# A change to a kernel

A Trainium2 kernel in Tile for eight cores. Each change is traced through the code before it is run; then its result is given, and at the end why.

## The inputs

From the reference program:

~~~python
kernel_name = 'mk_prb_d1_jaxref_r4_564115'
~~~

The reference program's inputs, by name, type and shape, before any split over the cores:

~~~text
L0_attn_x: bfloat16 [8, 1024, 256]
L0_attn_Wq: bfloat16 [256, 256]
L0_attn_bq: bfloat16 [256]
L0_attn_Wk: bfloat16 [256, 256]
L0_attn_bk: bfloat16 [256]
L0_attn_Wv: bfloat16 [256, 256]
L0_attn_bv: bfloat16 [256]
L0_attn_Wo: bfloat16 [256, 256]
L0_attn_bo: bfloat16 [256]
L0_attn_g1: bfloat16 [256]
L0_attn_b1: bfloat16 [256]
L0_attn_W1: bfloat16 [256, 1024]
L0_attn_c1: bfloat16 [1024]
L0_attn_W2: bfloat16 [1024, 256]
L0_attn_c2: bfloat16 [256]
L0_attn_g2: bfloat16 [256]
L0_attn_b2: bfloat16 [256]
L0_ffn_gate_w: bfloat16 [8, 256]
L0_ffn_expert_w: bfloat16 [8, 256, 256]
~~~

## The kernel

This version passes the check below. Parts that the changes do not touch are left out, as marked.

~~~python
import ml_dtypes
import numpy as np
from concourse import bass, mybir
from concourse.libnrt import (
    PhysicalAddress,
    get_dma_mask_from_physical,
    logical_to_physical_core_id,
)
BF = mybir.dt.bfloat16
F32 = mybir.dt.float32
I32 = mybir.dt.int32
U32 = mybir.dt.uint32
ALU = mybir.AluOpType
ACTF = mybir.ActivationFunctionType
AX = mybir.AxisListType
S, D, H, HD, FFN, E, NT = 1024, 256, 16, 16, 1024, 8, 8
WIN = 160
PAD = 64
EPS = 1e-5
RANGE = 60
PRO = (64, 0)
def input_shard_spec():
    return {"L0_attn_x": (("core_a", "core_b", "hbm"), None, None)}
def _tables(nc):
    p = np.arange(128)[:, None]
    c = np.arange(32)[None, :]
    first = np.zeros((128, 128), np.float32)
    first[0] = 1.0
    tab = np.concatenate(
        [
            np.eye(128),
            c >= p % 32,
            c <= p % 32,
            first,
            np.broadcast_to(E - np.arange(E), (128, E)),
            (p % 64) // 16 == np.arange(4)[None, :],
            p < np.arange(128)[None, :],
            np.ones((128, 128)),
            np.broadcast_to(128 * np.arange(8), (128, 8)),
            np.broadcast_to(128 * np.tril(np.ones((8, 8)), -1).reshape(-1), (128, 64)),
            np.broadcast_to(np.arange(16), (128, 16)),
        ],
        axis=1,
    )
    return nc.inline_tensor(tab.astype(ml_dtypes.bfloat16), name="tab")
def _band(nc):
    d = np.arange(640)[None, :] - 256 - np.arange(128)[:, None]
    return nc.inline_tensor(np.where(np.abs(d) <= 64, 0.0, -1e30).astype(np.float32), name="band")
def kernel(tc, ins, outs):
    nc = tc.nc
    out = outs[0]
    x = ins["L0_attn_x"]
    V, A, P, PE, SP = nc.vector, nc.scalar, nc.gpsimd, nc.tensor, nc.sync
    from contextlib import ExitStack
    es = ExitStack()
    with es:
        cp = es.enter_context(tc.sbuf_pool(name="const", bufs=1))
        wk = es.enter_context(tc.sbuf_pool(name="work", bufs=3))
        ps_s = es.enter_context(tc.psum_pool(name="ps_s", bufs=2))
        ps_m = es.enter_context(tc.psum_pool(name="ps_m", bufs=2))
        ps_av = es.enter_context(tc.psum_pool(name="ps_av", bufs=2))
        es.enter_context(tc.manual_schedule(engines={mybir.EngineType.Pool, mybir.EngineType.SP}))
        def ct(shape, dt, name):
            return cp.tile(shape, dt, name=name)
        def zero(eng, ap):
            eng.memset(ap.bitcast(F32), 0.0)
# ... lines 67 to 69 left out
        A.dma_start(out=tab[:], in_=_tables(nc)[:, :])
        for c in range(4):
            SP.dma_start(out=xt[:, 2 * c : 2 * c + 2, :], in_=xv[:, 2 * c : 2 * c + 2, :])
        def load_w(name, kt, n, eng):
            t = ct([128, kt, n], BF, name)
            eng.dma_start(out=t[:], in_=ins[name][:, :].rearrange("(k p) n -> p k n", p=128))
            return t
        ident = tab[:, 0:128]
        tri = tab[:, 128:192].rearrange("p (a c) -> p a c", a=2)
        firstrow = tab[:, 192:320]
# ... lines 80 to 86 left out
        Wq = load_w("L0_attn_Wq", 2, D, A)
        Wv = load_w("L0_attn_Wv", 2, D, SP)
        def load_pp(name, k):
            t = ct([128, k], BF, name + "_b")
            SP.dma_start(out=t[:], in_=ins[name][:].rearrange("(k p) -> p k", p=128))
            return t
        def load_bc(name):
            t = ct([128, D], BF, name + "_r")
            SP.dma_start(out=t[:], in_=ins[name][:].partition_broadcast(128))
            return t
        def load_row(name):
            t = ct([1, D], BF, name + "_r")
            SP.dma_start(out=t[:], in_=ins[name][:].unsqueeze(0))
            return t
        bqb = load_pp("L0_attn_bq", 2)
        Wo = load_w("L0_attn_Wo", 2, D, SP)
        bvb = load_pp("L0_attn_bv", 2)
        bo = load_row("L0_attn_bo")
        gw = ct([E, D], BF, "gw")
        SP.dma_start(out=gw[:], in_=ins["L0_ffn_gate_w"][:, :])
        ew = ct([128, E, 2, D], BF, "ew")
        ewv = ins["L0_ffn_expert_w"][:, :, :].rearrange("e (f p) h -> p e f h", p=128)
        for c in range(2):
            SP.dma_start(out=ew[:, 4 * c : 4 * c + 4], in_=ewv[:, 4 * c : 4 * c + 4])
        W1 = load_w("L0_attn_W1", 2, FFN, SP)
        b1b = load_pp("L0_attn_b1", 2)
        g1b = load_pp("L0_attn_g1", 2)
# ... lines 114 to 117 left out
        g2 = load_bc("L0_attn_g2")
        W2 = load_w("L0_attn_W2", 8, D, SP)
        kx = ct([128, 2, 2, 16, 4, 32], BF, "kx")
        vs = ct([128, 4, NT, 4, 17], BF, "vs")
        vbdf = [ct([128, 4352], BF, f"vbd{hf}") for hf in range(2)]
        vbd = [v[:].rearrange("p (i s t g d) -> p i s t g d", i=4, s=4, t=4, g=4) for v in vbdf]
        qT = ct([128, 2, S + 2 * PAD], BF, "qT")
        nhalf = ct([128, 8], F32, "nhalf")
        epst = ct([128, 1], F32, "epst")
# ... lines 127 to 132 left out
        es_at = ExitStack()
        atp = es_at.enter_context(tc.sbuf_pool(name="attn", bufs=1))
        NPT = 4
        PT = [atp.tile([128, 2, 4, 576], BF, name=f"PT{i}") for i in range(NPT)]
# ... lines 137 to 158 left out
        NJ = 15
        xs = nc.dram_tensor("xs", [NJ * 128, D], BF)
        ys = nc.dram_tensor("ys", [NJ * 128, D], BF)
        SP.dma_start(out=xs[:, :].rearrange("(j p) d -> p j d", p=128),
                     in_=wz[:, 0:D].unsqueeze(1).to_broadcast([128, NJ, D]))
        wps = ps_av.tile([128, 512], F32, name="av")
        for n in range(26):
            PE.matmul(wps[:], lhsT=wz[:, 0:128], rhs=wz[:], start=True, stop=True)
        mv0 = [wk.tile([128, 2, 2], F32, name=f"mv0{c}") for c in range(4)]
        sds = {}
        def ln0_stats(c):
            for j in range(2):
                st = wk.tile([128, 6], F32, name="st0")
                V.bn_stats(out=st[:], in_=xt[:, 2 * c + j, :])
                V.bn_aggr(out=mv0[c][:, j, :], in_=st[:])
            sds[c] = wk.tile([128, 2], F32, name="sd")
            A.activation(sds[c][:], mv0[c][:, :, 1], ACTF.Sqrt, bias=epst[:])
            if c == 3:
                A.activation(dummy[:, 2:4], sds[c][:], ACTF.Exp, scale=-1.0)
        def ln0_apply(c):
            V.reciprocal(out=mv0[c][:, :, 1], in_=sds[c][:])
            tp = ps_m.tile([128, 2, 256], BF, name="mm")
# ... lines 181 to 192 left out
        def proj(hf):
            cs = slice(512 * hf, 512 * hf + 512)
            for pt in range(2):
                pk = ps_s.tile([128, 2, 512], F32, name="s")
# ... lines 197 to 200 left out
                kT = wk.tile([128, 16, 32], BF, name="kT")
# ... lines 202 to 206 left out
        def vproj(t):
            pv = ps_av.tile([128, 4, 4, 16], F32, name="av")
            for k in range(2):
                PE.matmul(pv[:], lhsT=xnT[:, k, 128 * t : 128 * t + 128],
                          rhs=Wv[:, k, :].rearrange("p (g i d) -> p i g d", g=4, i=4),
                          start=k == 0, stop=k == 1)
            if t % 2:
                A.copy(vs[:, :, t, :, 0:16], pv[:])
            else:
                V.tensor_copy(vs[:, :, t, :, 0:16], pv[:])
        vdram = [nc.dram_tensor(f"vdram{hf}", [128, 1088], BF) for hf in range(2)]
        def vspread(hf):
            ts = slice(4 * hf, 4 * hf + 4)
            SP.dma_start(out=vdram[hf].rearrange("p (i t n) -> p i t n", i=4, t=4),
                         in_=vs[:, :, ts].rearrange("p i t g d -> p i t (g d)"))
            for i in range(4):
                SP.dma_start(
                    out=vbd[hf][32 * i : 32 * i + 32, i].rearrange("j s t g d -> j s (t g d)"),
                    in_=vdram[hf].rearrange("(s j) (i n) -> j i s n", s=4, i=4)[:, i])
# ... lines 226 to 230 left out
        xsb = ct([128, NJ, D], BF, "xsb")
        def gate_scores():
            gp = ps_m.tile([128, 2, E], BF, name="mm")
# ... lines 234 to 236 left out
            sc = ps_m.tile([128, NT, E], F32, name="mm")
# ... lines 238 to 241 left out
            scs = wk.tile([128, NT, E], F32, name="scs")
            V.tensor_copy(scs[:], sc[:])
            mx = wk.tile([128, NT], F32, name="mx")
            V.tensor_reduce(out=mx[:], in_=scs[:], axis=AX.X, op=ALU.max)
            eq = wk.tile([128, NT, E], F32, name="eq")
# ... lines 247 to 249 left out
            code = wk.tile([128, NT], F32, name="code")
            V.tensor_reduce(out=code[:], in_=eq[:], axis=AX.X, op=ALU.max)
            V.tensor_tensor(out=oh[:, 0:NT, :], in0=code[:].unsqueeze(2).to_broadcast([128, NT, E]), in1=eb, op=ALU.is_equal)
        def gate_sort():
            rk = ps_m.tile([128, NT + 1, E], F32, name="mm")
# ... lines 255 to 258 left out
            rks = wk.tile([128, NT + 1, E], F32, name="rks")
            V.tensor_copy(rks[:], rk[:])
            w = wk.tile([128, 16, E], F32, name="gw0")
            tl = wk.tile([128, E], F32, name="tl")
# ... lines 263 to 265 left out
            bs = wk.tile([128, E], F32, name="bs")
            V.tensor_tensor(out=w[:, 0:E, :], in0=below, in1=tl[:].unsqueeze(1).to_broadcast([128, E, E]), op=ALU.mult)
            V.tensor_reduce(out=bs[:], in_=w[:, 0:E, :], axis=AX.X, op=ALU.add)
            po = wk.tile([128, NT, E], F32, name="po")
            V.tensor_tensor(out=po[:], in0=rks[:, 0:NT, :], in1=bs[:].unsqueeze(1).to_broadcast([128, NT, E]), op=ALU.add)
            V.tensor_tensor(out=po[:], in0=po[:], in1=oh[:, 0:NT, :], op=ALU.mult)
            pos = wk.tile([128, NT], F32, name="pos")
# ... lines 273 to 282 left out
            en = wk.tile([1, E], F32, name="en")
# ... lines 284 to 287 left out
            te = wk.tile([1, 16], F32, name="te")
# ... lines 289 to 291 left out
        def load_sorted():
            for h in range(2):
                js = slice(8 * h, min(8 * h + 8, NJ))
                SP.dma_start(out=xsb[:, js, :], in_=xs[:, :].rearrange("(j p) d -> p j d", p=128)[:, js])
        weT = ct([128, E, 2, D], BF, "weT")
        xnb = ct([128, NT, D], BF, "xnb")
        base = ct([128, NT, D], BF, "base")
        c1f = ct([128, 8], F32, "c1f")
        W1g = ct([128, 2, FFN], BF, "W1g")
        dg1 = ct([128, 2, 128], BF, "dg1")
        def fold_wo():
            ro = wk.tile([128, D], BF, name="ro")
            rp = ps_m.tile([128, D], F32, name="mm")
            for k in range(2):
                PE.matmul(rp[:], lhsT=bvb[:, k : k + 1].to_broadcast([128, 128]), rhs=Wo[:, k, :],
                          start=k == 0, stop=False)
            PE.matmul(rp[:], lhsT=firstrow[0:1, :], rhs=bo[:], start=False, stop=True)
            A.copy(ro[:], rp[:])
            V.tensor_tensor(out=xnb[:], in0=xn[:], in1=ro[:].unsqueeze(1).to_broadcast([128, NT, D]), op=ALU.add)
        def fold_w1():
            c1p = ps_m.tile([128, 8], F32, name="mm")
            for f in range(8):
                for k in range(2):
                    PE.matmul(c1p[:, f : f + 1], lhsT=W1[:, k, 128 * f : 128 * f + 128], rhs=b1b[:, k : k + 1],
                              start=k == 0, stop=k == 1)
            V.tensor_tensor(out=c1f[:], in0=c1p[:], in1=c1[:], op=ALU.add)
            for k in range(2):
                V.tensor_scalar_mul(W1g[:, k, :], W1[:, k, :], g1[:, k : k + 1])
                V.tensor_scalar_mul(dg1[:, k, :], ident, g1[:, k : k + 1])
        def we_transpose(e):
            tp = ps_m.tile([128, 2, D], BF, name="mm")
            for k in range(2):
                for f in range(2):
                    PE.transpose(tp[:, k, 128 * f : 128 * f + 128], ew[:, e, f, 128 * k : 128 * k + 128], ident)
            if e % 2:
                A.copy(weT[:, e], tp[:])
            else:
                V.tensor_copy(weT[:, e], tp[:])
        def base_all():
            V.tensor_tensor(out=base[:], in0=xn[:], in1=xt[:], op=ALU.add)
            V.tensor_tensor(out=base[:], in0=base[:], in1=b2[:].unsqueeze(1).to_broadcast([128, NT, D]), op=ALU.add)
        n1T = ct([128, 2, S], BF, "n1T")
        rec = ct([128, NT, H], F32, "rec")
        obs, ots, us, mvs = {}, {}, {}, {}
        def pwin(tb, pr):
            return PT[tb % NPT][:, pr].rearrange("p g (k c) -> p g k c", c=288)[:, :, :, PRO[pr] : PRO[pr] + WIN]
        def scores(tb, pr, pt):
            v = pwin(tb, pr)
            sp = ps_s.tile([128, 2, 512], F32, name="s")
            for kk in range(2):
                kb = 4 * tb + 2 * pr + kk
                w0 = 32 * kb
                for rr in range(2):
                    PE.matmul(
                        sp[:, rr, WIN * kk : WIN * kk + WIN],
                        lhsT=kx[64 * rr : 64 * rr + 64, kb // 16, pt, kb % 16].rearrange("p i j -> p (i j)"),
                        rhs=qT[64 * rr : 64 * rr + 64, pt, w0 : w0 + WIN],
                        start=True, stop=True,
                    )
            A.activation(v[:, 2 * pt : 2 * pt + 2],
                         sp[:, :, 0 : 2 * WIN].rearrange("p r (k c) -> p r k c", c=WIN),
                         ACTF.Exp, scale=0.25)
        def mask(tb, pr):
            v = pwin(tb, pr)
            for a in range(2):
                V.tensor_tensor(
                    out=v[:, :, :, 128 * a : 128 * a + 32], in0=v[:, :, :, 128 * a : 128 * a + 32],
                    in1=tri[:, a, :].unsqueeze(1).unsqueeze(1).to_broadcast([128, 4, 2, 32]), op=ALU.mult)
        def attend(t, g, av):
            kbs = list(range(max(0, 4 * t - 2), min(31, 4 * t + 5) + 1))
            for n, kb in enumerate(kbs):
                tb, kk = kb // 4, kb % 4
                half = t - (tb - 1 if kk < 2 else tb)
                c0 = 256 * (kk % 2) + 128 * half
                PE.matmul(av[:, g], lhsT=PT[tb % NPT][:, kk // 2, g, c0 : c0 + 128],
                          rhs=vbd[kb // 16][:, :, kb % 4, kb // 4 % 4, g, :], start=n == 0, stop=n == len(kbs) - 1)
        def norm(t, av):
            avv = av[:].rearrange("p g i d -> p (g i) d")
            V.reciprocal(out=rec[:, t, :].unsqueeze(2), in_=avv[:, :, 16:17])
            obs[t] = wk.tile([128, H, HD], BF, name="ob")
            V.tensor_tensor(out=obs[t][:], in0=avv[:, :, 0:16],
                            in1=rec[:, t, :].unsqueeze(2).to_broadcast([128, H, HD]), op=ALU.mult)
        def o_transpose(t):
            tp = ps_m.tile([128, 2, 128], BF, name="mm")
            ob = obs[t][:].rearrange("p h d -> p (h d)")
            for k in range(2):
                PE.transpose(tp[:, k, :], ob[:, 128 * k : 128 * k + 128], ident)
            ots[t] = wk.tile([128, 2, 128], BF, name="OT")
            A.copy(ots[t][:], tp[:])
        def o_proj(t):
            pa = ps_m.tile([128, D], F32, name="mm")
            for k in range(2):
                PE.matmul(pa[:], lhsT=ots[t][:, k, :], rhs=Wo[:, k, :], start=k == 0, stop=k == 1)
            us[t] = wk.tile([128, D], F32, name="u")
            V.tensor_tensor(out=us[t][:], in0=pa[:], in1=xnb[:, t, :], op=ALU.add)
            st = wk.tile([128, 6], F32, name="st1")
            mvs[t] = wk.tile([128, 2], F32, name="mv1")
            V.bn_stats(out=st[:], in_=us[t][:])
            V.bn_aggr(out=mvs[t][:], in_=st[:])
            V.tensor_scalar_add(mvs[t][:, 1:2], mvs[t][:, 1:2], EPS)
            P.tensor_tensor(out=mvs[t][:, 1:2], in0=mvs[t][:, 1:2], in1=nhalf[:, 0:1], op=ALU.pow)
        n1s = {}
        def ln1(t):
            n1s[t] = wk.tile([128, D], BF, name="n1")
            V.tensor_scalar(out=n1s[t][:], in0=us[t][:], scalar1=mvs[t][:, 0:1], scalar2=mvs[t][:, 1:2],
                            op0=ALU.subtract, op1=ALU.mult)
        def n1_transpose(t):
            th = ps_m.tile([128, 2, 128], BF, name="mm")
            for k in range(2):
                PE.transpose(th[:, k, :], n1s[t][:, 128 * k : 128 * k + 128], ident)
            A.copy(n1T[:, :, 128 * t : 128 * t + 128], th[:])
        moe = ct([128, NT, D], BF, "moe")
        ysb = ct([128, NJ, D], BF, "ysb")
        xsTs = {}
        regs = []
        def load_experts():
            _, vals = nc.values_load_multi_w_load_instructions(
                tei[0:1, 0:NJ], engines=[mybir.EngineType.PE], min_val=0, max_val=E - 1,
                skip_runtime_bounds_check_because="clamped to E - 1 above, and a sum of 0/1 flags is not negative")
            regs.extend(vals)
        def job_transpose(j):
            tp = ps_m.tile([128, 2, 128], BF, name="mm")
            for k in range(2):
                PE.transpose(tp[:, k, :], xsb[:, j, 128 * k : 128 * k + 128], ident)
            xsTs[j] = wk.tile([128, 2, 128], BF, name="xsT")
            A.copy(xsTs[j][:], tp[:])
        def job_matmul(j):
            pm = ps_m.tile([128, D], F32, name="mm")
            for k in range(2):
                PE.matmul(pm[:], lhsT=xsTs[j][:, k, :], rhs=weT[:, bass.ds(regs[j], 1), k, :],
                          start=k == 0, stop=k == 1)
            V.tensor_copy(ysb[:, j, :], pm[:])
        def expert_out():
            SP.dma_start(out=ys[:, :].rearrange("(j p) d -> p j d", p=128), in_=ysb[:])
        def expert_gather(t):
            P.indirect_dma_start(
                out=moe[:, t, :], out_offset=None,
                in_=ys[:, :], in_offset=bass.IndirectOffsetOnAxis(ap=posi[:, t : t + 1], axis=0))
        ln0_stats(0)
        ln0_stats(1)
# ... lines 432 to 448 left out
        for tb in range(2):
            for pr in range(2):
                for pt in range(2):
                    scores(tb, pr, pt)
                mask(tb, pr)
                if tb == 1 and pr == 0:
                    fold_wo()
        jobs = list(range(NJ))
        pend = []
        def job_step():
            if jobs:
                j = jobs.pop(0)
                job_transpose(j)
                pend.append(j)
            if len(pend) > 1 or (pend and not jobs):
                job_matmul(pend.pop(0))
        okc = ct([128, NT], F32, "okc")
        flag = ct([1, 1], I32, "flag")
        def guard_tile(t):
            lo = wk.tile([128, H], F32, name="lo")
            V.tensor_single_scalar(lo[:], rec[:, t, :], 2.0**-RANGE, op=ALU.is_ge)
            V.scalar_tensor_tensor(out=lo[:], in0=rec[:, t, :], scalar=2.0**RANGE, in1=lo[:],
                                   op0=ALU.is_le, op1=ALU.mult)
            V.tensor_reduce(out=okc[:, t : t + 1], in_=lo[:], axis=AX.X, op=ALU.add)
        def guard_flag():
            okb = wk.tile([128, NT], BF, name="okb")
            V.tensor_copy(okb[:], okc[:])
            cnt = ps_m.tile([1, NT], F32, name="mm")
            PE.matmul(cnt[:], lhsT=ones[:, 0:1], rhs=okb[:], start=True, stop=True)
            cs = wk.tile([1, 1], F32, name="cs")
            V.tensor_reduce(out=cs[:], in_=cnt[:], axis=AX.X, op=ALU.add)
            V.tensor_copy(flag[:], cs[:])
        GT = ct([128, 4, 8, 256], BF, "GT")
        def ffn1(c):
            for f2 in range(4):
                pf = ps_s.tile([128, 2, 512], F32, name="s")
                for w in range(2):
                    f = 2 * f2 + w
                    for k in range(2):
                        PE.matmul(pf[:, w, 0:256], lhsT=W1g[:, k, 128 * f : 128 * f + 128],
                                  rhs=n1T[:, k, 256 * c : 256 * c + 256], start=k == 0, stop=k == 1)
                for w in range(2):
                    f = 2 * f2 + w
                    A.activation(GT[:, c, f, :], pf[:, w, 0:256], ACTF.Gelu_apprx_tanh, bias=c1f[:, f : f + 1])
        def safe_attention(chunks):
            with tc.sbuf_pool(name="safe", bufs=1) as sf:
                bias = sf.tile([128, 640], F32, name="bias")
                A.dma_start(out=bias[:], in_=_band(nc)[:, :])
                qc = sf.tile([128, 128], BF, name="qc")
                kc = sf.tile([128, 3, 4, 32], BF, name="kc")
                vc = sf.tile([128, 3, 2, 17], BF, name="vc")
                bc = sf.tile([128, 384], F32, name="bc")
                sc = sf.tile([128, 2, 384], F32, name="sc")
                mx = sf.tile([128, 2], F32, name="smx")
                pb = sf.tile([128, 2, 384], BF, name="pb")
                pT = sf.tile([128, 2, 384], BF, name="pT")
                rc = sf.tile([128, 2], F32, name="rc")
                ob = sf.tile([128, 4, 4, HD], BF, name="sob")
                oT = sf.tile([128, 2, 128], BF, name="soT")
                u = sf.tile([128, D], F32, name="su")
                st = sf.tile([128, 6], F32, name="sst")
                mv = sf.tile([128, 2], F32, name="smv")
                n1 = sf.tile([128, D], BF, name="sn1")
                def bound(v, hi):
                    return v.with_bounds(min_val=0, max_val=hi)
                with tc.For_i(0, NT, 1) as t:
                    T0 = bound(t - ((t + 7) >> 3) - ((t + 1) >> 3), NT - 3)
                    V.tensor_copy(bc[:], bias[:, bass.ds(bound((T0 - t) * 128 + 256, 256), 384)])
                    with tc.For_i(0, 8, 1) as n:
                        pt, i = bound(n >> 2, 1), bound(n % 4, 3)
                        V.tensor_copy(qc[:], qT[:, bass.ds(pt, 1), bass.ds(t * 128 + PAD, 128)]
                                      .rearrange("p o q -> p (o q)"))
                        for c in range(3):
                            Tc = T0 + c
                            V.tensor_copy(kc[:, c], kx[:, bass.ds(bound(Tc >> 2, 1), 1), bass.ds(pt, 1),
                                                       bass.ds(bound((Tc % 4) * 4, 12), 4), bass.ds(i, 1), :]
                                          .rearrange("p a b k i j -> p (a b k) (i j)"))
                        V.tensor_copy(vc[:], vs[:, bass.ds(i, 1), bass.ds(T0, 3), bass.ds(bound(pt * 2, 2), 2), :]
                                      .rearrange("p o t g d -> p (o t) g d"))
                        sp = ps_s.tile([128, 2, 512], F32, name="s")
                        for rr in range(2):
                            rows = slice(64 * rr, 64 * rr + 64)
                            PE.matmul(sp[:, rr, 0:384], lhsT=qc[rows], rhs=kc[rows], start=True, stop=True)
                        V.scalar_tensor_tensor(out=sc[:], in0=sp[:, :, 0:384], scalar=0.25,
                                               in1=bc[:].unsqueeze(1).to_broadcast([128, 2, 384]),
                                               op0=ALU.mult, op1=ALU.add)
                        V.tensor_reduce(out=mx[:], in_=sc[:], axis=AX.X, op=ALU.max)
                        V.tensor_tensor(out=sc[:], in0=sc[:],
                                        in1=mx[:].unsqueeze(2).to_broadcast([128, 2, 384]), op=ALU.subtract)
                        A.activation(pb[:], sc[:], ACTF.Exp)
                        tp = ps_m.tile([128, 2, 384], BF, name="mm")
                        for rr in range(2):
                            for c in range(3):
                                cs = slice(128 * c, 128 * c + 128)
                                PE.transpose(tp[:, rr, cs], pb[:, rr, cs], ident)
                        V.tensor_copy(pT[:], tp[:])
                        av = ps_av.tile([128, 2, 17], F32, name="av")
                        for rr in range(2):
                            for c in range(3):
                                PE.matmul(av[:, rr], lhsT=pT[:, rr, 128 * c : 128 * c + 128],
                                          rhs=vc[:, c, rr, :], start=c == 0, stop=c == 2)
                        V.reciprocal(out=rc[:].unsqueeze(2), in_=av[:, :, 16:17])
                        V.tensor_tensor(out=ob[:, bass.ds(bound(pt * 2, 2), 2), bass.ds(i, 1), :]
                                        .rearrange("p g o d -> p g (o d)"), in0=av[:, :, 0:16],
                                        in1=rc[:].unsqueeze(2).to_broadcast([128, 2, HD]), op=ALU.mult)
                    tp = ps_m.tile([128, 2, 128], BF, name="mm")
                    obf = ob[:].rearrange("p g i d -> p (g i d)")
                    for k in range(2):
                        PE.transpose(tp[:, k, :], obf[:, 128 * k : 128 * k + 128], ident)
                    V.tensor_copy(oT[:], tp[:])
                    pa = ps_m.tile([128, D], F32, name="mm")
                    for k in range(2):
                        PE.matmul(pa[:], lhsT=oT[:, k, :], rhs=Wo[:, k, :], start=k == 0, stop=k == 1)
                    V.tensor_tensor(out=u[:], in0=pa[:], in1=xnb[:, bass.ds(t, 1), :].rearrange("p o d -> p (o d)"), op=ALU.add)
                    V.bn_stats(out=st[:], in_=u[:])
                    V.bn_aggr(out=mv[:], in_=st[:])
                    V.tensor_scalar_add(mv[:, 1:2], mv[:, 1:2], EPS)
                    P.tensor_tensor(out=mv[:, 1:2], in0=mv[:, 1:2], in1=nhalf[:, 0:1], op=ALU.pow)
                    V.tensor_scalar(out=n1[:], in0=u[:], scalar1=mv[:, 0:1], scalar2=mv[:, 1:2],
                                    op0=ALU.subtract, op1=ALU.mult)
                    th = ps_m.tile([128, 2, 128], BF, name="mm")
                    for k in range(2):
                        PE.transpose(th[:, k, :], n1[:, 128 * k : 128 * k + 128], ident)
                    V.tensor_copy(n1T[:, :, bass.ds(t * 128, 128)], th[:])
                if chunks:
                    n1c = sf.tile([128, 2, 256], BF, name="n1c")
                    w1c = sf.tile([128, 2, 128], BF, name="w1c")
                    b1c = sf.tile([128, 1], F32, name="b1c")
                    with tc.For_i(0, 8 * chunks, 1) as n:
                        c, f = bound(n >> 3, chunks - 1), bound(n % 8, 7)
                        V.tensor_copy(n1c[:], n1T[:, :, bass.ds(bound(c * 256, 256 * chunks - 256), 256)])
                        V.tensor_copy(w1c[:], W1g[:, :, bass.ds(bound(f * 128, 896), 128)])
                        V.tensor_copy(b1c[:], c1f[:, bass.ds(f, 1)])
                        pf = ps_m.tile([128, 256], F32, name="mm")
                        for k in range(2):
                            PE.matmul(pf[:], lhsT=w1c[:, k, :], rhs=n1c[:, k], start=k == 0, stop=k == 1)
                        A.activation(GT[:, bass.ds(c, 1), bass.ds(f, 1), :].rearrange("p a b n -> p (a b n)"), pf[:],
                                     ACTF.Gelu_apprx_tanh, bias=b1c[:])
        for t in range(NT + 2):
            if t < NT:
                av = ps_av.tile([128, 4, 4, 17], F32, name="av")
            if t == 3:
                load_experts()
            for h in range(2):
                if t + 2 < NT:
                    scores(t + 2, h, 0)
                    scores(t + 2, h, 1)
                if h == 0 and 1 <= t <= NT:
                    o_transpose(t - 1)
                if t < NT:
                    attend(t, 2 * h, av)
                if h == 0 and 1 <= t <= NT:
                    o_proj(t - 1)
                if h == 1 and 2 <= t:
                    ln1(t - 2)
                if t < 4:
                    we_transpose(2 * t + h)
                if t == 4 and h == 0:
                    fold_w1()
                if t == 5 and h == 0:
                    base_all()
                if t + 2 < NT:
                    mask(t + 2, h)
                if t >= 3:
                    job_step()
                if t < NT:
                    attend(t, 2 * h + 1, av)
                if t >= 3:
                    job_step()
            if 2 <= t:
                n1_transpose(t - 2)
            if t >= 7:
                ffn1(t - 7)
            if t < NT:
                norm(t, av)
                guard_tile(t)
                if t == NT - 1:
                    guard_flag()
        while jobs or pend:
            job_step()
        expert_out()
        es_at.close()
        good = nc.values_load(flag[0:1, 0:1], min_val=0, max_val=S * H,
                              skip_runtime_bounds_check_because="a sum of S * H flags that are 0 or 1")
        with tc.If(good < S * H):
            safe_attention(3)
        fin = ct([128, NT, D], BF, "fin")
        recv = nc.dram_tensor("recv", [128, 8, NT, D], BF)
        def rest_of(t):
            V.tensor_tensor(out=base[:, t, :], in0=base[:, t, :], in1=moe[:, t, :], op=ALU.add)
        parts = [[0, 1], [2, 3], [4, 5], [6], [7]]
        mv2, p2s = {}, {}
        def ffn2_mm(c):
            tiles = parts[c]
            n = len(tiles)
            mv2[c] = mv = wk.tile([128, 2, 2], F32, name="mv2")
            p2s[c] = []
            for j, t in enumerate(tiles):
                p2 = (ps_av if c % 2 else ps_m).tile([128, D], F32, name="av" if c % 2 else "mm")
                p2s[c].append(p2)
                PE.matmul(p2[:], lhsT=firstrow[0:1, :], rhs=cb1[:], start=True, stop=False)
                for k in range(2):
                    PE.matmul(p2[:, 128 * k : 128 * k + 128], lhsT=n1T[:, k, 128 * t : 128 * t + 128],
                              rhs=dg1[:, k, :], start=False, stop=False)
                for f in range(8):
                    PE.matmul(p2[:], lhsT=GT[:, t // 2, f, 128 * (t % 2) : 128 * (t % 2) + 128], rhs=W2[:, f, :],
                              start=False, stop=f == 7)
                st = wk.tile([128, 6], F32, name="st2")
                V.bn_stats(out=st[:], in_=p2[:])
                V.bn_aggr(out=mv[:, j, :], in_=st[:])
            V.tensor_scalar_add(mv[:, 0:n, 1], mv[:, 0:n, 1], EPS)
        def ffn2_pow(c):
            n = len(parts[c])
            P.tensor_tensor(out=mv2[c][:, 0:n, 1], in0=mv2[c][:, 0:n, 1], in1=nhalf[:, 0:n], op=ALU.pow)
        def ffn2_fin(c):
            tiles, mv = parts[c], mv2[c]
            n = len(tiles)
            for t in tiles:
                rest_of(t)
            for j, t in enumerate(tiles):
                n2 = wk.tile([128, D], BF, name="n2")
                if j:
                    nm = wk.tile([128, 1], F32, name="nm")
                    V.scalar_tensor_tensor(out=nm[:], in0=mv[:, j, 0:1], scalar=-1.0, in1=mv[:, j, 1:2],
                                           op0=ALU.mult, op1=ALU.mult)
                    A.activation(n2[:], p2s[c][j][:], ACTF.Identity, scale=mv[:, j, 1:2], bias=nm[:])
                else:
                    V.tensor_scalar(out=n2[:], in0=p2s[c][j][:], scalar1=mv[:, j, 0:1], scalar2=mv[:, j, 1:2],
                                    op0=ALU.subtract, op1=ALU.mult)
                V.tensor_tensor(out=n2[:], in0=n2[:], in1=g2[:], op=ALU.mult)
                V.tensor_tensor(out=fin[:, t, :], in0=n2[:], in1=base[:, t, :], op=ALU.add)
            SP.dma_start(out=out[0].rearrange("(t p) d -> p t d", p=128)[:, tiles[0] : tiles[0] + n],
                         in_=fin[:, tiles[0] : tiles[0] + n])
        def gather(cc, c):
            tiles = parts[c]
            ts = slice(tiles[0], tiles[-1] + 1)
            for arm in tc.SwitchCoreId([mybir.EngineType.Pool, mybir.EngineType.SP], n=256):
                node = arm.logical // 128
                r = arm.logical % 8
                lead = arm.logical % 128 - r
                dst = logical_to_physical_core_id(lead, node, trn_type="TRN2")
                if r == 0:
                    total = 0
                    for q in range(1, 8):
                        src = logical_to_physical_core_id(lead + q, node, trn_type="TRN2")
                        total += bin(get_dma_mask_from_physical(src, dst)).count("1")
                    cc.wait_inc(cc.sems[c], total, acquire=[recv[:, :, ts]])
                    for t in tiles:
                        SP.dma_start(
                            out=out[1:8].rearrange("q (t p) d -> p t q d", p=128)[:, t],
                            in_=recv[:, 1:8, t])
                else:
                    pa = PhysicalAddress.from_phys(dst)
                    mask = get_dma_mask_from_physical(arm.pa.phys, dst)
                    cc.remote_dma(
                        recv[:, r, ts], fin[:, ts],
                        remote_sem=cc.sems[c], pid=pa.pnc, routing_id=pa.rid, dma_engine_mask=mask)
        with tc.collective(replica_groups=[list(range(8))], shared_outs=[recv[:]], sems=len(parts)) as cc:
            cc.wait_entry_barrier(synchronizes=[recv[:]])
            for t in range(4):
                expert_gather(t)
            ffn2_mm(0)
            ffn2_pow(0)
            for t in range(4, 8):
                expert_gather(t)
            ffn2_mm(1)
            ffn2_pow(1)
            ffn2_fin(0)
            gather(cc, 0)
            ffn1(3)
            ffn2_mm(2)
            ffn2_pow(2)
            ffn2_fin(1)
            gather(cc, 1)
            ffn2_mm(3)
            ffn2_mm(4)
            ffn2_pow(3)
            ffn2_fin(2)
            gather(cc, 2)
            ffn2_fin(3)
            ffn2_pow(4)
            gather(cc, 3)
            ffn2_fin(4)
            gather(cc, 4)
~~~

## The check

Each version is built for the chip and then run in the instruction-level simulator with its race detector on. The run must end, and the outputs must be finite and agree with the reference within bounds. A version can fail by a data race, a semaphore race, a deadlock, NaN or inf, wrong values, a read of memory that it has not written, or a refusal by the build. The simulator fills memory that was never written with NaN and refuses most reads of bytes that still belong to an earlier tile. Tile gives a tile its slot at its first write; tiles of one tag take their slots in the order in which the code first writes them, while other ready work may be reordered; a deadlock over slots is found when the kernel is built.

## Change 1, to the kernel above

~~~diff
--- before.py
+++ after.py
@@ -45,7 +45,7 @@
     return nc.inline_tensor(tab.astype(ml_dtypes.bfloat16), name="tab")
 def _band(nc):
     d = np.arange(640)[None, :] - 256 - np.arange(128)[:, None]
-    return nc.inline_tensor(np.where(np.abs(d) <= 64, 0.0, -1e30).astype(np.float32), name="band")
+    return nc.inline_tensor(np.where(np.abs(d) <= 64, 0.0, -1e30).astype(ml_dtypes.bfloat16), name="band")
 def kernel(tc, ins, outs):
     nc = tc.nc
     out = outs[0]
@@ -409,20 +409,25 @@
                 tei[0:1, 0:NJ], engines=[mybir.EngineType.PE], min_val=0, max_val=E - 1,
                 skip_runtime_bounds_check_because="clamped to E - 1 above, and a sum of 0/1 flags is not negative")
             regs.extend(vals)
-        def job_transpose(j):
-            tp = ps_m.tile([128, 2, 128], BF, name="mm")
-            for k in range(2):
-                PE.transpose(tp[:, k, :], xsb[:, j, 128 * k : 128 * k + 128], ident)
-            xsTs[j] = wk.tile([128, 2, 128], BF, name="xsT")
-            A.copy(xsTs[j][:], tp[:])
-        def job_matmul(j):
-            pm = ps_m.tile([128, D], F32, name="mm")
-            for k in range(2):
-                PE.matmul(pm[:], lhsT=xsTs[j][:, k, :], rhs=weT[:, bass.ds(regs[j], 1), k, :],
-                          start=k == 0, stop=k == 1)
-            V.tensor_copy(ysb[:, j, :], pm[:])
-        def expert_out():
-            SP.dma_start(out=ys[:, :].rearrange("(j p) d -> p j d", p=128), in_=ysb[:])
+        def job_transpose(p):
+            n = min(2, NJ - 2 * p)
+            tp = ps_m.tile([128, 2, 2, 128], BF, name="mm")
+            for q in range(n):
+                for k in range(2):
+                    PE.transpose(tp[:, q, k, :], xsb[:, 2 * p + q, 128 * k : 128 * k + 128], ident)
+            xsTs[p] = wk.tile([128, 2, 2, 128], BF, name="xsT")
+            A.copy(xsTs[p][:, 0:n], tp[:, 0:n])
+        def job_matmul(p):
+            n = min(2, NJ - 2 * p)
+            pm = ps_m.tile([128, 2, D], F32, name="mm")
+            for q in range(n):
+                for k in range(2):
+                    PE.matmul(pm[:, q], lhsT=xsTs[p][:, q, k, :], rhs=weT[:, bass.ds(regs[2 * p + q], 1), k, :],
+                              start=k == 0, stop=k == 1)
+            V.tensor_copy(ysb[:, 2 * p : 2 * p + n, :], pm[:, 0:n])
+            if p in (3, 7):
+                js = slice(8 * (p // 4), 2 * p + n)
+                SP.dma_start(out=ys[:, :].rearrange("(j p) d -> p j d", p=128)[:, js], in_=ysb[:, js])
         def expert_gather(t):
             P.indirect_dma_start(
                 out=moe[:, t, :], out_offset=None,
@@ -453,7 +458,7 @@
                 mask(tb, pr)
                 if tb == 1 and pr == 0:
                     fold_wo()
-        jobs = list(range(NJ))
+        jobs = list(range(8))
         pend = []
         def job_step():
             if jobs:
@@ -478,6 +483,7 @@
             cs = wk.tile([1, 1], F32, name="cs")
             V.tensor_reduce(out=cs[:], in_=cnt[:], axis=AX.X, op=ALU.add)
             V.tensor_copy(flag[:], cs[:])
+        band = _band(nc)
         GT = ct([128, 4, 8, 256], BF, "GT")
         def ffn1(c):
             for f2 in range(4):
@@ -492,31 +498,35 @@
                     A.activation(GT[:, c, f, :], pf[:, w, 0:256], ACTF.Gelu_apprx_tanh, bias=c1f[:, f : f + 1])
         def safe_attention(chunks):
             with tc.sbuf_pool(name="safe", bufs=1) as sf:
-                bias = sf.tile([128, 640], F32, name="bias")
-                A.dma_start(out=bias[:], in_=_band(nc)[:, :])
-                qc = sf.tile([128, 128], BF, name="qc")
-                kc = sf.tile([128, 3, 4, 32], BF, name="kc")
+                ef = ew[:].rearrange("p e f h -> p (e f h)")
+                bc = ef[:, 0:768].bitcast(F32)
+                u = ef[:, 768:1280].bitcast(F32)
+                kc = ef[:, 1280:1664].rearrange("p (c b j) -> p c b j", c=3, b=4)
+                qc = ef[:, 1664:1792]
+                ob = ef[:, 1792:2048].rearrange("p (g i d) -> p g i d", g=4, i=4)
+                oT = ef[:, 2048:2304].rearrange("p (k q) -> p k q", k=2)
+                n1 = ef[:, 2304:2560]
+                n1c = ef[:, 2560:3072].rearrange("p (k q) -> p k q", k=2)
+                w1c = ef[:, 3072:3328].rearrange("p (k q) -> p k q", k=2)
+                xf = xsb[:].rearrange("p j d -> p (j d)")
+                sc = xf[:, 0:1536].bitcast(F32).rearrange("p (r n) -> p r n", r=2)
+                pb = xf[:, 1536:2304].rearrange("p (r n) -> p r n", r=2)
+                pT = xf[:, 2304:3072].rearrange("p (r n) -> p r n", r=2)
+                bias = xf[:, 3072:3712]
+                A.dma_start(out=bias, in_=band[:, :])
                 vc = sf.tile([128, 3, 2, 17], BF, name="vc")
-                bc = sf.tile([128, 384], F32, name="bc")
-                sc = sf.tile([128, 2, 384], F32, name="sc")
                 mx = sf.tile([128, 2], F32, name="smx")
-                pb = sf.tile([128, 2, 384], BF, name="pb")
-                pT = sf.tile([128, 2, 384], BF, name="pT")
                 rc = sf.tile([128, 2], F32, name="rc")
-                ob = sf.tile([128, 4, 4, HD], BF, name="sob")
-                oT = sf.tile([128, 2, 128], BF, name="soT")
-                u = sf.tile([128, D], F32, name="su")
                 st = sf.tile([128, 6], F32, name="sst")
                 mv = sf.tile([128, 2], F32, name="smv")
-                n1 = sf.tile([128, D], BF, name="sn1")
                 def bound(v, hi):
                     return v.with_bounds(min_val=0, max_val=hi)
                 with tc.For_i(0, NT, 1) as t:
                     T0 = bound(t - ((t + 7) >> 3) - ((t + 1) >> 3), NT - 3)
-                    V.tensor_copy(bc[:], bias[:, bass.ds(bound((T0 - t) * 128 + 256, 256), 384)])
+                    V.tensor_copy(bc, bias[:, bass.ds(bound((T0 - t) * 128 + 256, 256), 384)])
                     with tc.For_i(0, 8, 1) as n:
                         pt, i = bound(n >> 2, 1), bound(n % 4, 3)
-                        V.tensor_copy(qc[:], qT[:, bass.ds(pt, 1), bass.ds(t * 128 + PAD, 128)]
+                        V.tensor_copy(qc, qT[:, bass.ds(pt, 1), bass.ds(t * 128 + PAD, 128)]
                                       .rearrange("p o q -> p (o q)"))
                         for c in range(3):
                             Tc = T0 + c
@@ -529,19 +539,19 @@
                         for rr in range(2):
                             rows = slice(64 * rr, 64 * rr + 64)
                             PE.matmul(sp[:, rr, 0:384], lhsT=qc[rows], rhs=kc[rows], start=True, stop=True)
-                        V.scalar_tensor_tensor(out=sc[:], in0=sp[:, :, 0:384], scalar=0.25,
-                                               in1=bc[:].unsqueeze(1).to_broadcast([128, 2, 384]),
+                        V.scalar_tensor_tensor(out=sc, in0=sp[:, :, 0:384], scalar=0.25,
+                                               in1=bc.unsqueeze(1).to_broadcast([128, 2, 384]),
                                                op0=ALU.mult, op1=ALU.add)
-                        V.tensor_reduce(out=mx[:], in_=sc[:], axis=AX.X, op=ALU.max)
-                        V.tensor_tensor(out=sc[:], in0=sc[:],
+                        V.tensor_reduce(out=mx[:], in_=sc, axis=AX.X, op=ALU.max)
+                        V.tensor_tensor(out=sc, in0=sc,
                                         in1=mx[:].unsqueeze(2).to_broadcast([128, 2, 384]), op=ALU.subtract)
-                        A.activation(pb[:], sc[:], ACTF.Exp)
+                        A.activation(pb, sc, ACTF.Exp)
                         tp = ps_m.tile([128, 2, 384], BF, name="mm")
                         for rr in range(2):
                             for c in range(3):
                                 cs = slice(128 * c, 128 * c + 128)
                                 PE.transpose(tp[:, rr, cs], pb[:, rr, cs], ident)
-                        V.tensor_copy(pT[:], tp[:])
+                        V.tensor_copy(pT, tp[:])
                         av = ps_av.tile([128, 2, 17], F32, name="av")
                         for rr in range(2):
                             for c in range(3):
@@ -552,86 +562,36 @@
                                         .rearrange("p g o d -> p g (o d)"), in0=av[:, :, 0:16],
                                         in1=rc[:].unsqueeze(2).to_broadcast([128, 2, HD]), op=ALU.mult)
                     tp = ps_m.tile([128, 2, 128], BF, name="mm")
-                    obf = ob[:].rearrange("p g i d -> p (g i d)")
+                    obf = ob.rearrange("p g i d -> p (g i d)")
                     for k in range(2):
                         PE.transpose(tp[:, k, :], obf[:, 128 * k : 128 * k + 128], ident)
-                    V.tensor_copy(oT[:], tp[:])
+                    V.tensor_copy(oT, tp[:])
                     pa = ps_m.tile([128, D], F32, name="mm")
                     for k in range(2):
                         PE.matmul(pa[:], lhsT=oT[:, k, :], rhs=Wo[:, k, :], start=k == 0, stop=k == 1)
-                    V.tensor_tensor(out=u[:], in0=pa[:], in1=xnb[:, bass.ds(t, 1), :].rearrange("p o d -> p (o d)"), op=ALU.add)
-                    V.bn_stats(out=st[:], in_=u[:])
+                    V.tensor_tensor(out=u, in0=pa[:], in1=xnb[:, bass.ds(t, 1), :].rearrange("p o d -> p (o d)"), op=ALU.add)
+                    V.bn_stats(out=st[:], in_=u)
                     V.bn_aggr(out=mv[:], in_=st[:])
                     V.tensor_scalar_add(mv[:, 1:2], mv[:, 1:2], EPS)
                     P.tensor_tensor(out=mv[:, 1:2], in0=mv[:, 1:2], in1=nhalf[:, 0:1], op=ALU.pow)
-                    V.tensor_scalar(out=n1[:], in0=u[:], scalar1=mv[:, 0:1], scalar2=mv[:, 1:2],
+                    V.tensor_scalar(out=n1, in0=u, scalar1=mv[:, 0:1], scalar2=mv[:, 1:2],
                                     op0=ALU.subtract, op1=ALU.mult)
                     th = ps_m.tile([128, 2, 128], BF, name="mm")
                     for k in range(2):
                         PE.transpose(th[:, k, :], n1[:, 128 * k : 128 * k + 128], ident)
                     V.tensor_copy(n1T[:, :, bass.ds(t * 128, 128)], th[:])
                 if chunks:
-                    n1c = sf.tile([128, 2, 256], BF, name="n1c")
-                    w1c = sf.tile([128, 2, 128], BF, name="w1c")
                     b1c = sf.tile([128, 1], F32, name="b1c")
                     with tc.For_i(0, 8 * chunks, 1) as n:
                         c, f = bound(n >> 3, chunks - 1), bound(n % 8, 7)
-                        V.tensor_copy(n1c[:], n1T[:, :, bass.ds(bound(c * 256, 256 * chunks - 256), 256)])
-                        V.tensor_copy(w1c[:], W1g[:, :, bass.ds(bound(f * 128, 896), 128)])
+                        V.tensor_copy(n1c, n1T[:, :, bass.ds(bound(c * 256, 256 * chunks - 256), 256)])
+                        V.tensor_copy(w1c, W1g[:, :, bass.ds(bound(f * 128, 896), 128)])
                         V.tensor_copy(b1c[:], c1f[:, bass.ds(f, 1)])
                         pf = ps_m.tile([128, 256], F32, name="mm")
                         for k in range(2):
                             PE.matmul(pf[:], lhsT=w1c[:, k, :], rhs=n1c[:, k], start=k == 0, stop=k == 1)
                         A.activation(GT[:, bass.ds(c, 1), bass.ds(f, 1), :].rearrange("p a b n -> p (a b n)"), pf[:],
                                      ACTF.Gelu_apprx_tanh, bias=b1c[:])
-        for t in range(NT + 2):
-            if t < NT:
-                av = ps_av.tile([128, 4, 4, 17], F32, name="av")
-            if t == 3:
-                load_experts()
-            for h in range(2):
-                if t + 2 < NT:
-                    scores(t + 2, h, 0)
-                    scores(t + 2, h, 1)
-                if h == 0 and 1 <= t <= NT:
-                    o_transpose(t - 1)
-                if t < NT:
-                    attend(t, 2 * h, av)
-                if h == 0 and 1 <= t <= NT:
-                    o_proj(t - 1)
-                if h == 1 and 2 <= t:
-                    ln1(t - 2)
-                if t < 4:
-                    we_transpose(2 * t + h)
-                if t == 4 and h == 0:
-                    fold_w1()
-                if t == 5 and h == 0:
-                    base_all()
-                if t + 2 < NT:
-                    mask(t + 2, h)
-                if t >= 3:
-                    job_step()
-                if t < NT:
-                    attend(t, 2 * h + 1, av)
-                if t >= 3:
-                    job_step()
-            if 2 <= t:
-                n1_transpose(t - 2)
-            if t >= 7:
-                ffn1(t - 7)
-            if t < NT:
-                norm(t, av)
-                guard_tile(t)
-                if t == NT - 1:
-                    guard_flag()
-        while jobs or pend:
-            job_step()
-        expert_out()
-        es_at.close()
-        good = nc.values_load(flag[0:1, 0:1], min_val=0, max_val=S * H,
-                              skip_runtime_bounds_check_because="a sum of S * H flags that are 0 or 1")
-        with tc.If(good < S * H):
-            safe_attention(3)
         fin = ct([128, NT, D], BF, "fin")
         recv = nc.dram_tensor("recv", [128, 8, NT, D], BF)
         def rest_of(t):
@@ -703,30 +663,81 @@
                     cc.remote_dma(
                         recv[:, r, ts], fin[:, ts],
                         remote_sem=cc.sems[c], pid=pa.pnc, routing_id=pa.rid, dma_engine_mask=mask)
+        def step(t):
+            if t < NT:
+                av = ps_av.tile([128, 4, 4, 17], F32, name="av")
+            if t == 3:
+                load_experts()
+            for h in range(2):
+                if t + 2 < NT:
+                    scores(t + 2, h, 0)
+                    scores(t + 2, h, 1)
+                if h == 0 and 1 <= t <= NT:
+                    o_transpose(t - 1)
+                if t < NT:
+                    attend(t, 2 * h, av)
+                if h == 0 and 1 <= t <= NT:
+                    o_proj(t - 1)
+                if h == 1 and 2 <= t:
+                    ln1(t - 2)
+                if t < 4:
+                    we_transpose(2 * t + h)
+                if t == 4 and h == 0:
+                    fold_w1()
+                if t == 5 and h == 0:
+                    base_all()
+                if t + 2 < NT:
+                    mask(t + 2, h)
+                for _ in range({3: 1, 4: 2, 5: 2, 6: 1}.get(t, 0)):
+                    job_step()
+                if t < NT:
+                    attend(t, 2 * h + 1, av)
+            if 2 <= t:
+                n1_transpose(t - 2)
+            if t < NT:
+                norm(t, av)
+                guard_tile(t)
+            if t == NT - 1:
+                guard_flag()
+        for t in range(7):
+            step(t)
         with tc.collective(replica_groups=[list(range(8))], shared_outs=[recv[:]], sems=len(parts)) as cc:
             cc.wait_entry_barrier(synchronizes=[recv[:]])
+            step(7)
+            ffn1(0)
             for t in range(4):
                 expert_gather(t)
+            step(8)
+            ffn1(1)
+            for t in range(4, 6):
+                expert_gather(t)
+            step(9)
+            for t in range(6, 8):
+                expert_gather(t)
+            ffn1(2)
+            good = nc.values_load(flag[0:1, 0:1], min_val=0, max_val=S * H,
+                                  skip_runtime_bounds_check_because="a sum of S * H flags that are 0 or 1")
+            with tc.If(good < S * H):
+                safe_attention(3)
             ffn2_mm(0)
             ffn2_pow(0)
-            for t in range(4, 8):
-                expert_gather(t)
             ffn2_mm(1)
+            ffn2_fin(0)
             ffn2_pow(1)
-            ffn2_fin(0)
             gather(cc, 0)
             ffn1(3)
+            ffn2_fin(1)
+            gather(cc, 1)
             ffn2_mm(2)
             ffn2_pow(2)
-            ffn2_fin(1)
-            gather(cc, 1)
+            ffn2_fin(2)
             ffn2_mm(3)
             ffn2_mm(4)
+            gather(cc, 2)
             ffn2_pow(3)
-            ffn2_fin(2)
-            gather(cc, 2)
             ffn2_fin(3)
             ffn2_pow(4)
             gather(cc, 3)
             ffn2_fin(4)
             gather(cc, 4)
+        es_at.close()
~~~

### Trace

1. The diff in order.
 - `_band`: inline tensor F32 to bf16.
 - `job_transpose/job_matmul`: take pairs. Tags "mm" and "xsT" get `[128, 2, 2, 128]` BF and `[128, 2, D]` F32. `expert_out` becomes two DMAs of `ys`.
 - `jobs`: 15 to 8 entries. `band` is made outside the If.
 - `safe_attention`: most scratch becomes views of `ew` and `xsb`.
 - Loop: becomes `step(t)`. Steps 7 to 9, the expert gathers, `ffn1(0..2)` and the `If` move inside the collective. `es_at.close()` moves to the end.
 - Tail: `ffn2_*` and `gather(cc, c)` are reordered.

2. Pair shapes. `tp` is 2·2·128·2 = 1024 B and `pm` is 2·256·4 = 2048 B, each within one bank. In `pm`, q=0 runs k=0 with start, then k=1 with stop. Only then does q=1 issue its start, which clears the bank's written bits. Could that spoil q=0? The Trainium skill's PSUM page says that bits, not data, are cleared, and q=0 gets no further matmul, so its sums stay. The columns of q=0 and q=1 are disjoint.

3. Last pair. For p=7, n = min(2, 15-14) = 1. `A.copy(xsTs[p][:, 0:n], tp[:, 0:n])` and the copy from `pm[:, 0:n]` touch only the written half, and `regs[14]` exists. The DMAs are js = 0:8 at p=3 (2·3+2 = 8) and 8:15 at p=7 (14+1). All of `ysb` is written before it leaves, and all 15 blocks of `ys` are covered.

4. Are all jobs drained, now that `while jobs or pend` is gone? Calls are 2 at t=3, 4 at t=4, 4 at t=5 and 2 at t=6. Call 1 only transposes pair 0; call 2 transposes 1 and multiplies 0; call 8 transposes 7 and multiplies 6; call 9 multiplies 7. Call 9 falls at t=5, h=1, so both `ys` stores precede every gather. The later calls do nothing.

5. `weT` for the first multiply. Call 2 is at t=3, h=1, behind `we_transpose(7)` in the same half, so every expert is written. `load_experts()` at t=3 fills `regs` before that. At most two `xsT` tiles are pending, against three slots. The "mm" tiles of a pair are each emptied by one copy, so they return their slots.

6. View bounds. `ew` has 8·2·256 = 4096 elements, and the last view ends at 3328. `bc` is 768 bf16 = 384 F32, and `u` is 512 bf16 = 256 F32. `kc` is 384 = 3·4·32. `xsb` has 3840; `sc` takes 1536 bf16 = 768 F32 = 2·384, and `bias` ends at 3712. Views do not overlap within either tile. The F32 views start at byte 0 or 1536, multiples of 4.

7. Who still needs the old bytes? `ew` is last read by `we_transpose(7)` at t=3. `xsb` is last read by `job_transpose(7)` in call 8, at t=5. Both come earlier in code than the If, and the views are of the same tiles, so the write-after-read is tracked. Each view is written before its read inside the branch: `bias` by the DMA, `bc`, `qc`, `kc` by copies, `sc`, `pb`, `pT` in sequence, `ob` by eight trips of n, `oT`, `u`, `n1` in sequence, and `n1c`, `w1c` per trip.

8. Types. The `A.dma_start(out=bias, in_=band[:, :])` moves bf16 to bf16, so no cast is asked of an HWDGE queue. The copy to `bc` converts on VectorE. In bf16, -1e30 is rounded but remains huge, and 0 is exact; masked exponents are still 0.

9. `ffn1` inputs. `step(t)` transposes tile t-2. After step 7, tiles 0 to 5 exist; chunk 0 needs 0 and 1. `ffn1(1)` needs 2 and 3. `ffn1(2)` comes after step 9 and needs 4 and 5. `ffn1(3)` follows the If, so a taken branch, which rewrites n1T and chunks 0 to 2, feeds chunk 3 the repaired n1T.

10. Flag. `guard_flag` runs at t=7, after `guard_tile(7)`, with all eight columns of `okc` written. `values_load` of `flag` comes after that.

11. Can Pool's fixed order block? It is: entry barrier, pow for tile 6, gathers 0 to 3, pow for tile 7, gathers 4, 5, then 6, 7. The gathers need `ys`, stored by SP before the barrier, and nothing after them. The barrier needs only peers that reach the collective, and no step before it waits on a later one. No cycle.

12. Tail slots. `ffn2_mm(0)` holds both "mm" and `ffn2_mm(1)` both "av". `ffn2_fin(0)` and `ffn2_fin(1)` free them before `ffn2_mm(2)` takes two "mm"; `ffn2_fin(2)` frees those before `ffn2_mm(3)` takes an "av" and `ffn2_mm(4)` an "mm". `mv2` has at most two live of three slots.

13. Tail order on Pool and SP. Each `ffn2_pow(c)` stands before its `ffn2_fin(c)`: pow 1 between fin 0 and `gather(cc, 0)`, and pow 3 after `gather(cc, 2)`. Each `gather(cc, c)` follows `ffn2_fin(c)`, so `fin` is written before it is sent. The lead core's `cc.wait_inc` needs only senders, which wait for nothing from the lead past the barrier.

14. Space. The attention pool (4·9216 = 36864 B) now coexists with a safe pool of some hundreds of bytes; "xsT" grows 3·512 B. The growth is about 2 KB. Several const tiles are in left-out lines, so the total cannot be formed. The aliasing of about 15 KB of scratch keeps the growth small. This remains a risk.

15. Control flow in the collective. `SwitchCoreId` branches there already; an `If` with loops is new. Pool work of the gathers precedes it, and its scratch is private to the core. The printed lines show no collective wait inside the branch.

16. Forecast. No certain fault was found. The riskiest new access is the overlay of `xsb` by `bias` and `sc`. It is closed by the `range({3: 1, 4: 2, 5: 2, 6: 1}.get(t, 0))` schedule, which reads the last block by t=5, and by the views sharing the tile. What remains is a build refusal over space or over loops in the collective. The version is expected to pass.

Verdict before the run: it passes the check (chance of passing: 75 in 100).

### Result

The version passed the check.

## Why change 1 passed

A near version produced NaN or inf:

~~~text
concourse.bass_interp.WorkerFailure: Worker process crashed during simulation: 1 (exit code 1), 2 (exit code 1), 5 (exit code 1), 6 (exit code 1), 8 (exit code 1)
Worker 1 raised bass_rust.NonfiniteError: ys has 12800 nan elements, 39.0625% of the runs that the gather moves
(The other workers' errors are in this exception's `raised`, and on stderr.)
~~~

From that version to this one:

~~~diff
--- before.py
+++ after.py
@@ -689,5 +689,5 @@
                 if t + 2 < NT:
                     mask(t + 2, h)
-                if 3 <= t <= 6:
+                for _ in range({3: 1, 4: 2, 5: 2, 6: 1}.get(t, 0)):
                     job_step()
                 if t < NT:
~~~

The place most easily broken was the job drain. The change drops `while jobs or pend: job_step()` and sends the second half of `ys` only from `job_matmul`, under `if p in (3, 7)`. Eight pairs take nine `job_step` calls: call 1 only transposes pair 0, call 8 transposes pair 7 and multiplies pair 6, and only call 9 multiplies pair 7. `for _ in range({3: 1, 4: 2, 5: 2, 6: 1}.get(t, 0))`, run for both h, gives 2 + 4 + 4 + 2 = 12 calls; call 9 falls at t=5, h=1, before the collective and every gather.

The near version's `if 3 <= t <= 6` gives 4·2 = 8 calls. Pair 7 is never multiplied, so blocks 8 to 14 of `ys` are never stored. The message fits: 12800 / 0.390625 = 32768 = 128·256, one gathered tile, and 12800 is 50 rows of 256. Likely 50 of that tile's 128 tokens had rows in blocks 8 to 14; the message does not name the gather.

The rule comes from the code: n pairs (n at least 2) in this one-deep pipeline need n + 1 calls. In the earlier kernel the loop's 28 calls already covered the 16 that 15 jobs need, the `while` loop stood behind them as a safeguard, and `expert_out()` stored all of `ys`. Other risks, such as the views of `ew` and `xsb`, rest on earlier last reads.

On a chip. No chip run of this version is shown, and a pass in the simulator leaves that open.

The trace in hindsight. The forecast was right. Step 4 decided it: it counted the calls and found that the ninth is needed, exactly the call the near version lacks. A false step: step 1 says "the expert gathers" "move inside the collective", but `expert_gather` already stood inside `with tc.collective` before the change; only their places there alter. The sizes recounted (36864, 15360 bytes of old scratch, 12 calls) hold. The pass settles the doubts of steps 14 and 15: the pools fit, and the build takes the `If` with loops inside the collective. Step 14 rested partly on left-out tiles. Whether this data takes the `safe_attention` branch is not shown by the result.

To carry over. When a drain loop is replaced by a fixed number of pipeline steps, count the calls against items plus pipeline depth, and check that any store tied to the last item is reached before its first reader.
